# A change to a kernel

A Trainium2 kernel in raw Bass for eight cores. Each change is traced through the code before it is run; then its result is given, and at the end why.

## The inputs

The reference program's inputs, by name, type and shape, before any split over the cores:

~~~text
L0_attn_x: float32 [8, 2048, 2048]
L0_attn_Wi: float32 [128, 2048]
L0_attn_Wo: float32 [2048, 128]
L0_attn_A_log: float32 [128, 16]
L0_attn_Wb: float32 [16, 128]
L0_attn_Wc: float32 [16, 128]
L0_attn_Wdt: float32 [128, 128]
L0_attn_b_dt: float32 [128]
L0_attn_Wg: float32 [128, 2048]
L0_ffn_w_norm: float32 [2048]
L0_ffn_w_gv: float32 [16384, 2048]
L0_ffn_w_out: float32 [2048, 8192]
~~~

## The kernel

This version passes the check below. Parts that the changes do not touch are left out, as marked.

~~~python
import contextlib
import numpy as np
import concourse.bass as bass
import concourse.mybir as mybir
from concourse.bass_utils import run_bass_kernel_spmd
F32 = mybir.dt.float32
BF16 = mybir.dt.bfloat16
FP8 = mybir.dt.float8e4
FP16 = mybir.dt.float16
ALU = mybir.AluOpType
AF = mybir.ActivationFunctionType
AX = mybir.AxisListType
S = 2048
D = 2048
NSC = 128
KST = 16
H = 8192
TS = 512
NTS = S // TS
DC = D // 128
HC = H // 128
NT = S // 128
HALF = S // 2
# ... lines 24 to 30 stand in the diff
        self.n = 0
        self.items = []
        self.seen = {}
    def wait(self, *tokens):
        for tok in tokens:
            if tok is None:
                continue
            h, v = tok
            if self.seen.get(id(h), 0) >= v:
                continue
            self.seen[id(h)] = v
            self.items.append((None, h, v))
    def do(self, fn, count=True):
        if count:
            self.n += 1
        self.items.append((fn, self.h if count else None, 1))
        return (self.h, self.n)
    def dma(self, slot, fn):
        slot.n += 16
        self.items.append((fn, slot.h, 16))
        return (slot.h, slot.n)
# ... lines 52 to 63 left out
def build_program():
    nc = bass.Bass("TRN2", target_bir_lowering=False)
    st = contextlib.ExitStack()
    def din(name, shape):
        return nc.dram_tensor(name, shape, F32, kind="ExternalInput").ap()
    xq = din("xq", [NTS, 4, 128, 4 * TS])
    xn = din("xn", [NT, 128, D])
# ... lines 71 to 73 left out
    wbT = din("wbT", [NSC, KST])
    wcT = din("wcT", [NSC, KST])
    woT = din("woT", [NSC, D])
    alog = din("alog", [NSC, KST])
    bdt = din("bdt", [NSC, 1])
    wnrep = din("wnrep", [128, D])
    wgvt = din("wgvt", [HC, 2, 128, DC * 128])
    woutT = din("woutT", [HC, 128, D])
    out = nc.dram_tensor("out", [NT, 128, D], F32, kind="ExternalOutput").ap()
# ... lines 83 to 89 stand in the diff
    po = Queue(st, nc, "sPOOL")
    sp = Queue(st, nc, "sSP")
    def slot(name):
        return Slot(st, nc, name)
    def sb(stack, name, shape, dt, side="left"):
        return stack.enter_context(nc.sbuf_tensor(name, shape, dt, side=side))
    def ps(stack, name, shape, dt=F32):
        return stack.enter_context(nc.psum_tensor(name, shape, dt))
    onesf = sb(st, "onesf", [128, 128], F32)
    identf = sb(st, "identf", [128, 128], F32)
    identb = sb(st, "identb", [128, 128], BF16)
    magn = sb(st, "magn", [128, 1], F32)
    magp = sb(st, "magp", [128, 1], F32)
# ... lines 103 to 105 left out
    accg = sb(st, "accg", [128, 2 * HC], F32)
    acco = sb(st, "acco", [128, 2 * HC], F32)
    red2 = sb(st, "red2", [128, 2], F32)
    wsc = sb(st, "wsc", [128, 8], F32)
    st1 = sb(st, "st1", [128, 16 * NT], F32)
    hcl = sb(st, "hcl", [128, NT], F32)
    c1c = sb(st, "c1c", [128, NT], F32)
    c2c = sb(st, "c2c", [128, NT], F32)
    SUM, SSQ, MU, MU2, VAR, SD, RS, V1, V2, SD2, RI, GM, HM, RH, SR, SUMB = range(16)
    def col(kind, i, n=1):
# ... lines 116 to 127 stand in the diff
    rcount = [-NFRONT % RING]
    def ring_load(src):
        s = rcount[0] % RING
        rcount[0] += 1
        ap = rap[s]
        sp.wait(*rfree[s])
        tok = sp.dma(rslot[s], lambda e: e.dma_start(out=ap, in_=src))
        rfree[s] = []
        return s, ap, tok
    one = [slot(f"ld{i}") for i in range(4)]
# ... lines 138 to 145 left out
    wbc_b = sb(sB, "wbc_b", [NSC, 2 * KST], BF16, "right")
    alog_s = sb(sB, "alog_s", [NSC, KST], F32, "right")
    carry = sb(sB, "carry", [NSC, KST], F32, "right")
# ... lines 149 to 151 left out
    w_s = sb(sB, "w_s", [NSC, 2 * TS], F32, "right")
    sp2 = sb(sB, "sp2", [NSC, TS], F32, "right")
    ak = sb(sB, "ak", [NSC, 3 * TS], F32, "right")
    uk = sb(sB, "uk", [NSC, 2 * TS], F32, "right")
    stk = sb(sB, "stk", [NSC, 2 * TS], F32, "right")
# ... lines 157 to 163 stand in the diff
    wnb = sb(sA, "wnb", [128, D], F32)
    pA = contextlib.ExitStack()
    pz = ps(pA, "pz", [NSC, TS])
    pg = ps(pA, "pg", [NSC, TS])
    pb = ps(pA, "pb", [NSC, TS])
    pc = ps(pA, "pc", [NSC, TS])
    py = ps(pA, "py", [NSC, TS])
    pwo = ps(pA, "pwo", [128, 2 * TS])
    ptr = ps(pA, "ptr", [128, D // 2], BF16)
    xslot = [slot(f"xn{i}") for i in range(NX)]
    def chain(*fns):
        for f in fns:
            t = dv.do(f)
            dv.wait(t)
        return t
    t_small = None
    for ap, src in ((wdt_f[:], wdtT), (wbc_f[:, 0:KST], wbT), (wbc_f[:, KST:2 * KST], wcT),
                    (alog_s[:], alog), (bdt_s[:], bdt)):
# ... lines 182 to 184 left out
    po.wait(t_one)
# ... lines 186 to 188 left out
    po.wait(t_idf)
    t_idb = po.do(lambda e: e.tensor_copy(out=identb[:], in_=identf[:]))
    t_magp = dv.do(lambda e: e.memset(magp[:], MAGIC))
# ... lines 192 to 194 left out
    def cast_in(src, out, eng=dv):
        s, ap, tok = ring_load(src)
        eng.wait(tok)
# ... lines 198 to 204 left out
    def abs_act(n=1):
        for _ in range(n):
            i = g_next[0]
            if i >= len(g_tiles) - 2:
                return
            g_next[0] += 1
            s, ap, tok = ring_load(wgvt[g_tiles[i]])
            ac.wait(tok)
            t_absa[0] = ac.do(lambda e, ap=ap, i=i: e.activation(out=ap, in_=ap, func=AF.Abs,
                                                     accum_out=accg[:, i:i + 1]))
            rfree[s].append(t_absa[0])
    def abs_dve(n=1, keep=False):
        for _ in range(n):
# ... lines 218 to 221 left out
            s, ap, tok = ring_load(wgvt[g_tiles[i]])
            dv.wait(tok)
# ... lines 224 to 229 left out
    t_cast, t_zg, t_zb, t_gs, t_dtm, t_dt, t_w, t_sp = {}, {}, {}, {}, {}, {}, {}, {}
# ... lines 231 to 236 left out
    def zg_mm(q, c):
        pe.wait(t_cast[(q, c)], t_wib, t_wgb)
        if c == 0:
            pe.wait(t_w.get(q - 1), t_dt.get(q - 1))
# ... lines 241 to 246 left out
    def zg_out(q):
        ac.wait(t_zg[q], t_pcl.get(q - 2))
        t_zb[q] = ac.do(lambda e: e.copy(out=half(zbf, q), in_=pz[:]))
        ac.wait(t_ybf.get(q - 2))
# ... lines 251 to 253 left out
    def softplus(q):
        d = half(dt_s, q)
        ac.wait(t_dtm[q], t_small, t_akl.get(q - 2))
        ac.do(lambda e: e.activation(out=d, in_=pg[:], func=AF.Relu, bias=bdt_s[:]))
        ac.wait(t_dt.get(q - 1))
# ... lines 259 to 267 left out
    def dt_w(q):
# ... lines 269 to 271 left out
        dv.wait(t_dt[q], t_uk.get(16 * q - 17))
        t_w[q] = dv.do(lambda e: e.tensor_mul(out=half(w_s, q), in0=d, in1=pz[:]))
    NSTEP = 4 * KST
    t_ak, t_uk, t_st, t_p, t_pb, t_pc, t_y = {}, {}, {}, {}, {}, {}, {}
# ... lines 276 to 278 left out
    def emit_ak(t):
        q, k = divmod(t, KST)
        po.wait(t_na[0], t_dt[q], t_st.get(t - 3))
# ... lines 282 to 286 left out
    def emit_bc(t, dst, c, kept, after):
        q, k = divmod(t, KST)
        pe.wait(t_wbc, t_zb[q], after)
# ... lines 290 to 294 left out
    def emit_uk(t):
        q = t // KST
        dv.wait(t_pb[t], t_w[q])
        t_uk[t] = dv.do(lambda e: e.tensor_mul(out=half(uk, t), in0=half(w_s, q), in1=pb[:]))
    def scan_dve(t):
        q, k = divmod(t, KST)
        dv.wait(t_ak[t], t_uk[t], t_cy.get(t - KST), t_car)
# ... lines 302 to 306 left out
        dv.wait(t_st[t], t_pc[t], t_y.get(t - 2))
# ... lines 308 to 310 left out
    def scan_pe(t):
        q, k = divmod(t, KST)
        if t + 2 < NSTEP:
            emit_bc(t + 2, pb, 0, t_pb, t_uk[t + 1])
        if t + 1 < NSTEP:
            emit_bc(t + 1, pc, KST, t_pc, t_p[t])
        pe.wait(t_p[t], t_idf)
        if k == 0:
            pe.wait(t_ybf.get(q - 1))
        t_y[t] = pe.do(lambda e: e.matmul(py[:], identf[:], half(pk, t), start=(k == 0),
                                          stop=(k == KST - 1)))
    def y_out(q):
        dv.wait(t_y[16 * q + 15], t_gs[q], t_ysp.get(q - 1))
# ... lines 324 to 329 stand in the diff
    t_rt, t_stat, t_scl = {}, {}, {}
    t_xn, t_s1, t_sq, t_g, t_gm, t_t, t_qb, t_tr, t_ev, t_wol = {}, {}, {}, {}, {}, {}, {}, {}, {}, {}
    def rs(i):
        return res[:, (i % NX) * D:(i % NX + 1) * D]
    def qbi(i):
        return qb[:, (i % 2) * D:(i % 2 + 1) * D]
    def xload(i):
        if i < NT:
            ac.wait(t_qb.get(i - NX))
            t_xn[i] = ac.dma(xslot[i % NX], lambda e: e.dma_start(out=rs(i), in_=xn[i]))
    def wo_mm(i, h):
        q = i // 4
        pe.wait(t_ybf[q], t_wob, t_s1.get((i, 0) if h else (i - 1, 1)))
        for c in range(2):
            t_wol[(i, h)] = pe.do(lambda e, c=c: e.matmul(
                pwo[:, c * TS:(c + 1) * TS], half(ybf, q)[:, (i % 4) * 128:(i % 4 + 1) * 128],
                wo_s[:, (2 * h + c) * TS:(2 * h + c + 1) * TS], start=True, stop=True),
                count=(c == 1))
        if i % 4 == 3 and h == 1:
            t_wol[q] = t_wol[(i, h)]
    def add_res(i, h):
        r = rs(i)[:, h * 1024:(h + 1) * 1024]
        dv.wait(t_wol[(i, h)], t_xn[i])
        t_s1[(i, h)] = dv.do(lambda e: e.scalar_tensor_tensor(
            out=r, in0=pwo[:], scalar=1.0, in1=r, op0=ALU.mult, op1=ALU.add,
            accum_out=col(SUMB if h else SUM, i)))
    def square(i):
        ac.wait(t_s1[(i, 0)], t_s1[(i, 1)], t_sq.get(i - 1))
        t_sq[i] = ac.do(lambda e: e.activation(out=sqj[:], in_=rs(i), func=AF.Square,
                                               accum_out=col(SSQ, i)))
    def root(i0, k, dst, src):
        c = lambda kind: col(kind, i0, 2)
        ac.wait(t_stat[(i0, k)], t_eps)
        t_rt[(i0, k)] = ac.do(lambda e: e.activation(out=c(dst), in_=c(src), func=AF.Sqrt,
                                                     bias=epsc[:]))
# ... lines 365 to 402 left out
    def round_act(i):
        ac.wait(t_t[i], t_mag, t_tr.get((i - 2, 1)))
        t_qb[i] = ac.do(lambda e: e.activation(out=qbi(i), in_=rs(i), func=AF.Identity,
                                               bias=magn[:]))
    def trans(i, h):
        pe.wait(t_qb[i], t_idb, t_ev.get((i, 0) if h else (i - 1, 1)))
# ... lines 409 to 510 left out
    po.wait(t_wob)
# ... lines 512 to 523 left out
    for t in range(NSTEP + 16 + 6):
        q, k = divmod(t, KST)
        if t < NSTEP:
            scan_dve(t)
            scan_pe(t)
            if q + 1 < 4:
# ... lines 530 to 533 left out
                elif k == 10:
                    zg_out(q + 1)
                elif k == 11:
                    softplus(q + 1)
                elif k == 13:
# ... lines 539 to 546 stand in the diff
                y_out(q)
                wo_mm(4 * q, 0)
        elif t >= NSTEP + 8:
            abs_dve(1)
        if t == NSTEP + 3:
            dv.wait(t_ak[NSTEP - 1], t_y[NSTEP - 1], t_pc[NSTEP - 1], t_ysp[3], (dv.h, dv.n))
            sB.close()
            Ta = sb(sQ, "Ta", [128, 3 * 8 * TS], FP16, "right")
            Bop = [bops(0, Ta), None]
            tsum = bsums(0, Ta)
# ... lines 557 to 559 left out
    dv.wait(t_ev[(NT - 1, 1)], t_qb[NT - 1], t_s1[(NT - 1, 1)], t_wol[3])
    sA.close()
    Tb = sb(sQ, "Tb", [128, 3 * 8 * TS], FP16, "right")
    sA = contextlib.ExitStack()
    dg = sb(sA, "dg", [128, 2 * TS], F32)
# ... lines 565 to 567 left out
    for b in range(NTS):
# ... lines 569 to 577 left out
        pe.wait(t, t_one, t_c1[b - 2] if b >= 2 else t_uk[NSTEP - 1], t_p[NSTEP - 1])
# ... lines 579 to 590 left out
    pe.wait(t, t_one, t_s1[(NT - 1, 1)])
# ... lines 592 to 597 left out
    t_mq = chain(lambda e: e.tensor_scalar_mul(out=wsc[:, 2:3], in0=wsc[:, 0:1], scalar1=1.0 / QB),
                 lambda e: e.tensor_scalar(out=c1c[:], in0=hcl[:], scalar1=wsc[:, 2:3],
                                           scalar2=None, op0=ALU.mult))
    t_pend = [t_ev[(NT - 1, 1)], t_mq, (pe.h, pe.n), (ac.h, ac.n), t_ysp[3]]
    pA.close()
    sA.close()
    sR.close()
    sF = contextlib.ExitStack()
    Mx = sb(sF, "Mx", [128, S], F32)
    NW = 3
    wop = sb(sF, "wop", [128, NW * 7 * 1024], FP8)
    wa21 = sb(sF, "wa21", [128, 1024], FP8)
    sn = sb(sF, "sn", [128, 4 * TS], F32)
# ... lines 611 to 618 stand in the diff
    oslot = [slot(f"qs{i}") for i in range(NO)]
    hslot = [slot(f"half{i}") for i in range(NHALF)]
    hfree = [[] for _ in range(NHALF)]
    hcount = [4]
    def half_load(src):
        s = hcount[0] % NHALF
        hcount[0] += 1
        ap = ring[:, s * 1024:(s + 1) * 1024]
        sp.wait(*hfree[s])
        tok = sp.dma(hslot[s], lambda e: e.dma_start(out=ap, in_=src))
        hfree[s] = []
        return s, ap, tok
# ... lines 631 to 633 left out
    GATE, VAL = 1, 0
# ... lines 635 to 644 left out
    def tern_half(jp, h, i, src=None, eng=None):
        s, ap, tok = src or half_load(wsrc(jp, h, i))
        eng = eng or po
        eng.wait(tok, t_mq)
# ... lines 649 to 651 left out
        ac.wait(t, t_as.get("A21") if i == 2 else None, before(jp, h))
        t_A[(jp, h, i)] = ac.do(lambda e: e.activation(out=out, in_=ap, func=AF.Sign,
                                                       bias=magn[:], saturate=False))
        hfree[s].append(t_A[(jp, h, i)])
    t_as = {}
    def wsums(jp, h):
        A = lambda n: aop(jp, h, n)
        def tt(o, x, y, op):
            t_as[(jp, h, o)] = dv.do(lambda e: e.tensor_tensor(out=A(o), in0=x, in1=y, op=op,
                                                                    saturate=False))
            return t_as[(jp, h, o)]
# ... lines 663 to 667 left out
        t = tt("S2", A("S1"), A("A11"), ALU.subtract)
        dv.wait(t)
        tt("S4", A("A12"), A("S2"), ALU.subtract)
    o_abs, t_qo, t_os = {}, {}, {}
    def osrc(i):
        return woutT[i // 2][:, (i % 2) * 1024:(i % 2 + 1) * 1024]
    def abs_half(i):
        s, ap, tok = half_load(osrc(i))
        ac.wait(tok)
# ... lines 677 to 699 stand in the diff
        t = dv.do(lambda e: e.tensor_reduce(out=red2[:, 1:2], in_=acco[:], axis=AX.X, op=ALU.add))
        pe.wait(t)
        t = pe.do(lambda e: e.matmul(bank[:, 0:1], onesf[:], red2[:, 1:2], start=True, stop=True))
        dv.wait(t)
        t_so[0] = chain(lambda e: e.tensor_scalar(
            out=wsc[:, 3:4], in0=bank[:, 0:1], scalar1=1.0 / (H * D), scalar2=EPS,
            op0=ALU.mult, op1=ALU.max))
        t_rd_o[0] = t_so[0]
        t_so[0] = chain(lambda e: e.reciprocal(out=wsc[:, 4:5], in_=wsc[:, 3:4]),
# ... lines 709 to 712 left out
    CH = (("P1", PA, "A11", "B11", True), ("P7", PD, "S3", "T3", True),
# ... lines 714 to 717 left out
    t_pr, t_sn, t_x, t_y, t_e, t_u, t_us, t_ua, t_mxx = {}, {}, {}, {}, {}, {}, {}, {}, {}
# ... lines 719 to 721 left out
    def products(n, xs):
        jp, tp, h = n // 4, (n // 2) % 2, 1 - n % 2
        for x in xs:
            name, b, a, t2, first = CH[x]
            if b == PA:
                pe.wait({"P1": t_y.get(n - 2), "P6": t_sn.get((n, "p1")),
                         "P5": t_sn.get((n, "u2"))}[name])
                if name == "P1":
                    pe.wait(t_sn.get((n - 2, "u4")), t_rd_o[0])
            elif b == PD:
                pe.wait(t_red.get(0) if n == NSET - 1 else None)
                pe.wait(t_x.get(n - 2) if first else t_sn[(n, "p7")])
            else:
                pe.wait((t_x if b == PB else t_y).get(n - 2))
            pe.wait(t_A[(jp, h, A_TOK[a])] if a in A_TOK else t_as[(jp, h, a)])
            pe.wait(t_T[(tp, int(t2[1]))] if t2[0] == "T" else None)
            w, m, o = aop(jp, h, a), Bop[tp][t2], bank(h, b)
            for k in range(8):
                t_pr[(n, name)] = pe.do(lambda e, k=k, w=w, m=m, o=o, first=first: e.matmul(
                    o, w[:, k * 128:(k + 1) * 128], m[:, k * TS:(k + 1) * TS],
                    start=(first and k == 0), stop=(k == 7), skip_group_check=not first),
                    count=(k == 7))
            if n == 4 * (HC // 4) - 1 and x == 2:
                mean_o(bank(GATE, PC))
        if tp == 1 and xs[-1] == 6:
            t_setend[(jp, h)] = t_pr[(n, "P5")]
    SN = {"p1": (0, "P1", PA), "u2": (1, "P6", PA), "u4": (2, "P5", PA), "p7": (3, "P7", PD)}
    def snap(n, name):
        h = 1 - n % 2
        i, prod, b = SN[name]
        ac.wait(t_pr[(n, prod)], (t_x if i < 2 else t_y).get(n - 1))
# ... lines 753 to 760 left out
    def combine(n, v):
        h, p, snv, sgv, uv, m, q = parts(n, v)
        o = sgv if h == GATE else uv
        if v == 0:
            dv.wait(t_pr[(n, "P2")], t_pr[(n, "P4")], t_sn[(n, "p1")], t_sn[(n, "u2")])
        else:
            dv.wait(t_pr[(n, "P3")], t_pr[(n, "P5")], t_sn[(n, "p7")], t_sn[(n, "u4")])
        dv.wait(t_mxx.get((n - 1, v)) if h == GATE else t_us.get(m - NU))
# ... lines 769 to 786 left out
    def through(n, v):
# ... lines 788 to 791 left out
        else:
            jp = n // 4
            ac.wait(t_u[m])
            t_us[m] = ac.dma(uslot[m % NU], lambda e: e.dma_start(
                out=u_sp[4 * q:4 * q + 4, jp].rearrange("t p w -> p t w"),
                in_=uv.rearrange("p (t w) -> p t w", t=4)))
            t_ua[m] = ac.do(lambda e: e.activation(out=sgv, in_=uv, func=AF.Abs))
    def largest(n, v):
        h, p, snv, sgv, uv, m, q = parts(n, v)
        o = Mx[:, q * TS:(q + 1) * TS].rearrange("p (t w) -> p t w", t=4)
        a = sgv.rearrange("p (t j w) -> p j t w", j=2, t=4)
        dv.wait(t_ua[m], t_mx0, t_mxx.get((n - 4, v)))
# ... lines 804 to 821 stand in the diff
        pe.wait(*(t_mxx[(n, v)] for n in (NSET - 3 + 2 * g,) for v in (0, 1)),
                t_x[NSET - 3 + 2 * g], t_y[NSET - 3 + 2 * g])
        for i in range(8):
            t_tr2[g] = pe.do(lambda e, i=i: e.transpose(
                bank2(h, 0)[:, i * 128:(i + 1) * 128],
                Mx[:, (8 * g + i) * 128:(8 * g + i + 1) * 128], identf[:]), count=(i == 7))
        dv.wait(t_tr2[g])
        t_red[g] = dv.do(lambda e: e.tensor_reduce(
            out=hcl[:, 8 * g:8 * g + 8].rearrange("p (t w) -> p t w", w=1),
            in_=bank2(h, 0).rearrange("p (t w) -> p t w", t=8), axis=AX.X, op=ALU.max))
# ... lines 832 to 834 left out
    def stage_scales(g):
        s = slice(8 * g, 8 * g + 8)
        c = lambda kind: col(kind, 8 * g, 8)
        dv.wait(t_red[g])
        t_sc[g] = chain(
            lambda e: e.tensor_mul(out=c2c[:, s], in0=hcl[:, s], in1=c1c[:, s]),
            lambda e: e.tensor_scalar_max(out=c2c[:, s], in0=c2c[:, s], scalar1=EPS),
            lambda e: e.reciprocal(out=hcl[:, s], in_=c2c[:, s]),
            lambda e: e.scalar_tensor_tensor(out=hcl[:, s], in0=hcl[:, s], scalar=QB,
                                             in1=c1c[:, s], op0=ALU.mult, op1=ALU.mult),
            lambda e: e.tensor_scalar(out=c2c[:, s], in0=c2c[:, s], scalar1=wsc[:, 5:6],
                                      scalar2=None, op0=ALU.mult),
            lambda e: e.tensor_scalar_mul(out=c(V1), in0=c(RS), scalar1=2.0),
            lambda e: e.scalar_tensor_tensor(out=c(V2), in0=c(MU), scalar=-1.0, in1=c(V1),
                                             op0=ALU.mult, op1=ALU.mult),
# ... lines 850 to 860 stand in the diff
            pe.wait(t_dgs[(g, k)], t_red[g], t_x[NSET - 2 + g], t_y[NSET - 2 + g])
            o = bank2(h, 2 - 2 * k)
# ... lines 863 to 869 stand in the diff
                    out=s2b[:, 2 * g * TS:2 * (g + 1) * TS], in_=o))
            else:
# ... lines 872 to 966 stand in the diff
                  dv if i % 2 == 0 else po)
    wsums(0, GATE)
    NSET = 2 * HC
    n_o = [0, 0]
    def job(n, i):
        jp, s = divmod(n, 4)
        if s in (0, 2) or jp == HC // 2 - 1:
            if jp < HC // 4:
# ... lines 975 to 981 left out
    for n in range(NSET):
# ... lines 983 to 1013 left out
        snap(n, "u2")
        if n == 0:
            tern_half(0, VAL, 3)
            t_mx0 = po.do(lambda e: e.memset(Mx[:], 0.0))
            wsums(0, VAL)
        if n == 0:
            job(n, 0)
        job(n, 1)
        job(n, 2)
        job(n, 3)
# ... lines 1024 to 1095 stand in the diff
    blk = st.enter_context(nc.Block())
    blk.tensor(pe.emit)
    blk.vector(dv.emit)
    blk.scalar(ac.emit)
    blk.gpsimd(po.emit)
    blk.sync(sp.emit)
# ... lines 1102 to 1133 left out
~~~

## The check

Each version is built for the chip and then run in the instruction-level simulator with its race detector on. The run must end, and the outputs must be finite and agree with the reference within bounds. A version can fail by a data race, a semaphore race, a deadlock, NaN or inf, wrong values, a read of memory that it has not written, or a refusal by the build. The simulator fills memory that was never written with NaN and refuses most reads of bytes that still belong to an earlier tile.

## Change 1, to the kernel above

~~~diff
--- before.py
+++ after.py
@@ -24,7 +24,7 @@
 EPS = 1e-5
 QB = 127.0
 MAGIC = 12582912.0
-RING = 5
+RING = 4
 class Queue:
     def __init__(self, stack, nc, name):
         self.h = stack.enter_context(nc.semaphore(name))
@@ -83,7 +83,8 @@
     u_sp = nc.dram_tensor("u_sp", [NT, HC // 2, 128, 256], F32, kind="Internal").ap()
     y_sp = nc.dram_tensor("y_sp", [NSC, S], F32, kind="Internal").ap()
     wo_sp = nc.dram_tensor("wo_sp", [NSC, D], BF16, kind="Internal").ap()
-    qo_sp = nc.dram_tensor("qo_sp", [HC, 128, D // 2], BF16, kind="Internal").ap()
+    wq_sp = nc.dram_tensor("wq_sp", [2, 4, 128, 8 * 7 * 256], BF16, kind="Internal").ap()
+    r_sp = nc.dram_tensor("r_sp", [NT, 128, D // 2], F32, kind="Internal").ap()
     pe = Queue(st, nc, "sPE")
     dv = Queue(st, nc, "sDVE")
     ac = Queue(st, nc, "sACT")
@@ -116,12 +117,12 @@
         return st1[:, kind * NT + i:kind * NT + i + n]
     sQ = contextlib.ExitStack()
     q1 = sb(sQ, "q1", [128, NTS * DC * TS], FP16)
-    NHALF = 5
+    NHALF = 4
     ring = sb(sQ, "ring", [128, NHALF * 1024], F32)
     sR = contextlib.ExitStack()
-    ringb = sb(sR, "ringb", [128, 3 * 2048], F32)
+    ringb = sb(sR, "ringb", [128, 2 * 2048], F32)
     rap = [ring[:, 0:2048], ring[:, 2048:4096]] + [ringb[:, i * 2048:(i + 1) * 2048]
-                                                   for i in range(3)]
+                                                   for i in range(2)]
     rslot = [slot(f"ring{i}") for i in range(RING)]
     rfree = [[] for _ in range(RING)]
     NFRONT = 2 + 16 + 1 + 2 * HC - 2
@@ -157,7 +158,7 @@
     pk = sb(sB, "pk", [NSC, 2 * TS], F32, "right")
     yf = sb(sB, "yf", [NSC, TS], F32, "right")
     ybf = sb(sA, "ybf", [NSC, 2 * TS], BF16)
-    NX = 3
+    NX = 4
     res = sb(sA, "res", [128, NX * D], F32)
     qb = sb(sA, "qb", [128, 2 * D], BF16)
     sqj = sb(sA, "sqj", [128, D], BF16)
@@ -324,6 +325,7 @@
         t_yf[q] = dv.do(lambda e: e.tensor_mul(out=yf[:], in0=py[:], in1=half(gsil, q)))
         dv.wait(t_yf[q], t_wol.get(q - 2))
         t_ybf[q] = dv.do(lambda e: e.tensor_copy(out=half(ybf, q), in_=yf[:]))
+    def y_store(q):
         po.wait(t_yf[q])
         t_ysp[q] = po.dma(one[2], lambda e: e.dma_start(
             out=y_sp[:, q * TS:(q + 1) * TS], in_=yf[:]))
@@ -539,8 +541,10 @@
                     dt_w(q + 1)
         if t + 2 < NSTEP:
             emit_ak(t + 2)
+        if t % KST == 1 and 0 < q <= 4:
+            y_store(q - 1)
+        abs_act(2 if t < NSTEP and t % 4 == 3 else 1)
         roots(t)
-        abs_act(2 if t < NSTEP and t % 4 == 3 else 1)
         tiles(t)
         if t < NSTEP:
             if k == KST - 1:
@@ -611,8 +615,8 @@
     sg = sb(sF, "sg", [128, 4 * TS], F32)
     NU = 3
     ub = sb(sF, "ub", [128, NU * 2 * TS], F32)
-    NO = 4
-    qo_t = sb(sF, "qo_t", [128, NO * 1024], FP8)
+    NO = 2
+    qo_t = sb(sF, "qo_t", [128, NO * 7 * TS], FP8)
     pF = contextlib.ExitStack()
     pvg = ps(pF, "pvg", [128, 8 * TS])
     uslot = [slot(f"us{i}") for i in range(NU)]
@@ -677,23 +681,32 @@
         o_abs[i] = ac.do(lambda e: e.activation(out=ap, in_=ap, func=AF.Abs,
                                                 accum_out=acco[:, i:i + 1]))
         hfree[s].append(o_abs[i])
-    def tern_o(i):
-        s, ap, tok = half_load(osrc(i))
+    def tern_o(k):
+        p, r = divmod(k, 2)
+        dp, j = divmod(p, HC // 2)
+        s, ap, tok = half_load(osrc(2 * (j + r * HC // 2) + dp))
         ac.wait(tok, t_so[0], t_magp)
         t = ac.do(lambda e: e.activation(out=ap, in_=ap, func=AF.Identity, scale=wsc[:, 4:5],
                                          bias=magp[:]))
-        if i >= 1:
-            store_o(i - 1)
-        ac.wait(t, t_os.get(i - NO))
-        t_qo[i] = ac.do(lambda e: e.activation(out=qo_t[:, (i % NO) * 1024:(i % NO + 1) * 1024],
-                                               in_=ap, func=AF.Sign, bias=magn[:],
-                                               saturate=False))
-        hfree[s].append(t_qo[i])
-    def store_o(i):
-        ac.wait(t_qo[i])
-        t_os[i] = ac.dma(oslot[i % NO], lambda e: e.dma_start(
-            out=qo_sp[i // 2][:, (i % 2) * 512:(i % 2 + 1) * 512],
-            in_=qo_t[:, (i % NO) * 1024:(i % NO + 1) * 1024].bitcast(BF16)))
+        ac.wait(t, t_os.get(p - NO))
+        tile = qo_t[:, (p % NO) * 7 * TS:(p % NO + 1) * 7 * TS]
+        t_qo[k] = ac.do(lambda e: e.activation(out=tile[:, r * 1024:(r + 1) * 1024], in_=ap,
+                                               func=AF.Sign, bias=magn[:], saturate=False))
+        hfree[s].append(t_qo[k])
+        if r == 1:
+            b = lambda i: tile[:, i * TS:(i + 1) * TS]
+            tt = lambda o, u, v: po.do(lambda e: e.tensor_tensor(
+                out=b(o), in0=b(u), in1=b(v), op=ALU.subtract, saturate=False))
+            po.wait(t_qo[k - 1], t_qo[k])
+            t1 = tt(4, 1, 0)
+            t3 = tt(6, 3, 1)
+            po.wait(t1)
+            t2 = tt(5, 3, 4)
+            po.wait(t2, t3)
+            po.wait(tt(1, 2, 5))
+            t_os[p] = po.dma(oslot[p % NO], lambda e: e.dma_start(
+                out=wq_sp[dp, j // 8][:, (j % 8) * 1792:(j % 8 + 1) * 1792],
+                in_=tile.bitcast(BF16)))
     t_so = [None]
     def mean_o(bank):
         dv.wait(o_abs[2 * HC - 1])
@@ -804,18 +817,29 @@
         t = dv.do(lambda e: e.tensor_max(out=o, in0=a[:, 0], in1=o))
         dv.wait(t)
         t_mxx[(n, v)] = dv.do(lambda e: e.tensor_max(out=o, in0=a[:, 1], in1=o))
+    GB = 8 * 7 * TS
     qoa = q1[:].bitcast(FP8)
+    wgr = [qoa[:, 0:GB], qoa[:, 32768:32768 + GB], None, None]
+    yr = qoa[:, GB:32768].bitcast(BF16)
+    uu = qoa[:, 32768 + GB:65536].bitcast(F32)
     s2b = c1b
-    yr, wo2 = ring[:, 3072:4096].bitcast(BF16), ring[:, 4096:5120].bitcast(BF16)
-    ta32 = Ta[:, 0:4 * D].bitcast(F32)
-    dg2 = ta32[:, D:2 * D]
-    q2c = ([Ta[:, 4 * D + k * 1024:4 * D + (k + 1) * 1024].bitcast(BF16) for k in range(4)] +
-           [Tb[:, k * 1024:(k + 1) * 1024].bitcast(BF16) for k in range(12)])
-    qslot = [slot(f"qo{i}") for i in range(16)]
-    stslot = [slot(f"ust{i}") for i in range(3)]
+    aops = [Ta[:, 0:7 * 1024], Tb[:, 0:7 * 1024]]
+    wo2 = Ta[:, 7168:8192].bitcast(BF16)
+    y32 = Ta[:, 8192:12288].bitcast(F32)
+    sqd = Tb[:, 7168:8192].bitcast(BF16)
+    lts = [None, Tb[:, 8192:12288].bitcast(F32)]
+    dg2 = [Ta[:, 0:4096].bitcast(F32), lts[1]]
+    wslot = [slot(f"wq{i}") for i in range(8)]
+    stslot = [slot(f"ust{i}") for i in range(4)]
     ltslot = [slot(f"lnt{i}") for i in range(2)]
+    rhslot = slot("rh")
+    wo2slot = slot("wo2")
     otslot = [slot(f"out{i}") for i in range(2)]
-    t_qo_in, t_ust, t_q2, t_mm2, t_lnt, t_out, t_r2, t_rd = {}, {}, {}, {}, {}, {}, {}, {}
+    ohslot = slot("outh")
+    NG = 64
+    t_row = [None]
+    t_w, t_ust, t_mul, t_add, t_A2, t_pd, t_fr = {}, {}, {}, {}, {}, {}, {}
+    t_lt, t_r, t_sq2, t_lst, t_rh, t_wo2, t_Y = {}, {}, {}, {}, {}, {}, {}
     t_red, t_tr2, t_sc, t_dgs, t_rows, t_s2b, t_yr = {}, {}, {}, {}, {}, {}, {}
     t_y0 = [None]
     def stage_max(g, h):
@@ -850,11 +874,12 @@
             lambda e: e.reciprocal(out=c(HM), in_=c2c[:, s]),
             lambda e: e.tensor_mul(out=c(HM), in0=c(HM), in1=c(V1)))
     def stage_diags(g):
-        dv.wait(t_sc[g], t_rows.get(0), t_pr[(NSET - 3, "P5")])
+        dv.wait(t_sc[g], t_rows.get(0), t_pr[(NSET - (3 if g == 0 else 1), "P5")])
+        dg = dg2[g]
         for k, ap in enumerate((hcl, col(HM, 0, NT))):
             for i in range(8):
                 t_dgs[(g, k)] = dv.do(lambda e, i=i, k=k, ap=ap: e.tensor_scalar(
-                    out=dg2[:, (8 * k + i) * 128:(8 * k + i + 1) * 128], in0=identf[:],
+                    out=dg[:, (8 * k + i) * 128:(8 * k + i + 1) * 128], in0=identf[:],
                     scalar1=ap[:, 8 * g + i:8 * g + i + 1], scalar2=None, op0=ALU.mult))
     def stage_rows(g, h):
         for k in (0, 1):
@@ -863,7 +888,7 @@
             for b in range(2):
                 t = t_rows[g] = pe.do(lambda e, b=b, o=o, k=k: e.matmul(
                     o[:, b * TS:(b + 1) * TS], onesf[:],
-                    dg2[:, (2 * k + b) * TS:(2 * k + b + 1) * TS], start=True, stop=True))
+                    dg2[0][:, (2 * k + b) * TS:(2 * k + b + 1) * TS], start=True, stop=True))
             if k == 0:
                 ac.wait(t, t_e[(NSET - 2, 0)], t_e[(NSET - 2, 1)])
                 t_s2b[g] = ac.do(lambda e, o=o: e.copy(
@@ -872,95 +897,268 @@
                 dv.wait(t, t_y0[0])
                 t_yr[g] = dv.do(lambda e, o=o: e.tensor_mul(
                     out=yr[:, 2 * g * TS:2 * (g + 1) * TS],
-                    in0=ta32[:, 2 * g * TS:2 * (g + 1) * TS], in1=o))
+                    in0=y32[:, 2 * g * TS:2 * (g + 1) * TS], in1=o))
     def first_loads():
         for f in hfree:
             sp.wait(*f)
-        sp.wait(t_pr[(NSET - 3, "P5")], *(t_os[i] for i in range(2 * HC - NO, 2 * HC)))
-        t_y0[0] = sp.dma(one[3], lambda e: e.dma_start(out=ta32[:, 0:S], in_=y_sp))
-        t_y0[0] = sp.dma(one[3], lambda e: e.dma_start(out=wo2, in_=wo_sp))
-        for b in range(4):
-            load_qo(b)
-    def load_u(i, c):
-        m = 8 * i + c
-        if m == 0:
+        sp.wait(t_pr[(NSET - 3, "P5")], *(t_os[p] for p in range(HC - NO, HC)))
+        t_y0[0] = sp.dma(one[3], lambda e: e.dma_start(out=y32, in_=y_sp))
+        load_wo2(0)
+        load_u(0)
+        load_w(0, 0)
+    def load_wo2(dp):
+        t_wo2[dp] = sp.dma(wo2slot, lambda e: e.dma_start(out=wo2,
+                                                         in_=wo_sp[:, dp * 1024:(dp + 1) * 1024]))
+    def load_w(dp, g):
+        for h in range(2):
+            t_w[(dp, g, h)] = sp.dma(wslot[2 * g + h], lambda e, h=h: e.dma_start(
+                out=wgr[g][:, h * GB // 2:(h + 1) * GB // 2].bitcast(BF16),
+                in_=wq_sp[dp, g][:, h * GB // 4:(h + 1) * GB // 4]))
+    def split(G):
+        return G // 32, (G // 4) % 8, G % 4
+    PARTS = ((0, 0), (0, 1), (1, 0), (1, 1))
+    AOPS = {"A11": 0, "A12": 1, "A22": 2, "A21": 3, "S1": 3, "S2": 4, "S3": 5, "S4": 6}
+    USER = {"A11": "P1", "A12": "P2", "A22": "P4", "A21": "P5", "S2": "P6", "S3": "P7", "S4": "P3"}
+    def a2(G, name):
+        c = AOPS[name] * 1024
+        return aops[G % 2][:, c:c + 1024]
+    def load_u(G):
+        if G >= NG:
+            return
+        dp, v, g = split(G)
+        if G == 0:
             sp.wait(*(t_us[k] for k in range(NSET - 2 - NU, NSET - 2)))
-        sp.wait(t_q2.get(m - 3))
-        t_ust[m] = sp.dma(stslot[m % 3], lambda e: e.dma_start(
-            out=ring[:, (m % 3) * 1024:(m % 3 + 1) * 1024].rearrange("p (j w) -> p j w", j=4),
-            in_=u_sp[i, 4 * c:4 * c + 4].rearrange("j p w -> p j w")))
-    def load_qo(b):
-        if b == 4:
-            sp.wait(t_pr[(NSET - 1, "P5")])
-        o = (qoa if b < 8 else qob)[:, b % 8 * 4 * D:(b % 8 + 1) * 4 * D]
-        t_qo_in[b] = sp.dma(qslot[b], lambda e: e.dma_start(
-            out=o.bitcast(BF16).rearrange("p (j w) -> p j w", j=4),
-            in_=qo_sp[4 * b:4 * b + 4].rearrange("j p w -> p j w")))
-    def quant(i, c):
-        m = 8 * i + c
-        uc = ring[:, (m % 3) * 1024:(m % 3 + 1) * 1024]
-        u3 = uc.rearrange("p (j w) -> p j w", j=8)
-        sc = s2b[:, i * 128:(i + 1) * 128].rearrange("p (j w) -> p j w", j=1).broadcast_to(
-            (128, 8, 128))
-        dv.wait(t_ust[m], t_s2b[i // 8])
-        t = dv.do(lambda e: e.tensor_tensor(out=u3, in0=u3, in1=sc, op=ALU.mult))
-        dv.wait(t, t_mm2.get(i - 2), t_pr[(NSET - (3 if m < 4 else 1), "P5")])
-        t_q2[m] = dv.do(lambda e: e.tensor_scalar(
-            out=q2c[(i % 2) * 8 + c], in0=uc, scalar1=MAGIC, scalar2=-MAGIC, op0=ALU.add,
-            op1=ALU.add))
-    def po_(i):
-        return pvg[:, (i % 2) * D:(i % 2 + 1) * D]
-    def lt(i):
-        return ta32[:, (i % 2) * D:(i % 2 + 1) * D]
-    def mm2_begin(i):
-        pe.wait(t_rd.get(i - 2), t_yr[i // 8], t_s2b[i // 8], t_y0[0],
-                t_yr.get(1), t_s2b.get(1))
-        for b in range(4):
-            pe.do(lambda e, b=b: e.matmul(
-                po_(i)[:, b * TS:(b + 1) * TS], yr[:, i * 128:(i + 1) * 128],
-                wo2[:, b * TS:(b + 1) * TS], start=True, stop=False), count=False)
-    def mm2(i, c):
-        pe.wait(t_q2[8 * i + c])
-        for j in range(8 * c, 8 * c + 8):
-            if i == 0 and j % 4 == 0:
-                pe.wait(t_qo_in[j // 4])
-            w = (qoa if j < HC // 2 else qob)[:, j % (HC // 2) * D:(j % (HC // 2) + 1) * D]
-            for b in range(4):
-                t = pe.do(lambda e, j=j, b=b, w=w: e.matmul(
-                    po_(i)[:, b * TS:(b + 1) * TS],
-                    q2c[(i % 2) * 8 + c][:, j % 8 * 128:(j % 8 + 1) * 128],
-                    w[:, b * TS:(b + 1) * TS],
-                    start=False, stop=(j == HC - 1)), count=(j == HC - 1 and b == 3))
-        t_mm2[i] = t
-    def load_ln(i):
-        sp.wait(t_out.get(i - 2), t_yr[1])
-        t = sp.dma(ltslot[i % 2], lambda e: e.dma_start(out=lt(i), in_=xn[i]))
-        ac.wait(t)
-        t_lnt[i] = ac.do(lambda e: e.activation(out=lt(i), in_=lt(i), func=AF.Identity,
-                                                scale=col(V1, i), bias=col(V2, i)))
-    def finish(i):
-        dv.wait(t_mm2[i], t_lnt[i])
-        t_r2[i] = dv.do(lambda e: e.scalar_tensor_tensor(
-            out=lt(i), in0=po_(i), scalar=c2c[:, i:i + 1], in1=lt(i), op0=ALU.mult, op1=ALU.add,
-            accum_out=col(SUM, i)))
-        ac.wait(t_r2[i])
-        t_rd[i] = ac.do(lambda e: e.activation(out=po_(i), in_=lt(i), func=AF.Square,
-                                               accum_out=col(SSQ, i)))
-        c = lambda k: col(k, i)
-        dv.wait(t_r2[i])
-        chain(lambda e: e.tensor_scalar_mul(out=c(MU), in0=c(SUM), scalar1=1.0 / D),
+        if G == 16:
+            sp.wait(*(t_us[k] for k in range(NSET - NU, NSET)))
+        for k, (a, b) in enumerate(PARTS):
+            sp.wait(t_A2.get((G - 1, k)))
+            t_ust[(G, k)] = sp.dma(stslot[k], lambda e, k=k, a=a, b=b: e.dma_start(
+                out=ring[:, k * 1024:(k + 1) * 1024].rearrange("p (j w) -> p j w", j=4),
+                in_=u_sp[2 * v + a, 4 * (4 * b + g):4 * (4 * b + g) + 4].rearrange(
+                    "j p w -> p j w")))
+    def mult(G):
+        if G >= NG:
+            return
+        dp, v, g = split(G)
+        for k, (a, b) in enumerate(PARTS):
+            i = 2 * v + a
+            u3 = ring[:, k * 1024:(k + 1) * 1024].rearrange("p (j w) -> p j w", j=8)
+            sc = s2b[:, i * 128:(i + 1) * 128].rearrange("p (j w) -> p j w", j=1).broadcast_to(
+                (128, 8, 128))
+            dv.wait(t_ust[(G, k)], t_s2b[0 if i < 8 else 2 + (i - 8) // 4])
+            t_mul[(G, k)] = dv.do(lambda e, u3=u3, sc=sc: e.tensor_tensor(
+                out=u3, in0=u3, in1=sc, op=ALU.mult))
+    def rounds(G):
+        if G >= NG:
+            return
+        for k in range(4):
+            uc = ring[:, k * 1024:(k + 1) * 1024]
+            ac.wait(t_mul[(G, k)], t_magp)
+            t_add[(G, k)] = ac.do(lambda e, uc=uc: e.activation(
+                out=uc, in_=uc, func=AF.Identity, bias=magp[:]))
+        for k, (a, b) in enumerate(PARTS):
+            name = f"A{a + 1}{b + 1}"
+            uc = ring[:, k * 1024:(k + 1) * 1024]
+            ac.wait(t_add[(G, k)], t_pd.get((G - 2, USER[name])), t_A2.get((G - 2, "S4")),
+                    t_rows[0] if G == 0 else t_pr[(NSET - 1, "P5")] if G == 1 else None)
+            t_A2[(G, k)] = t_A2[(G, name)] = ac.do(lambda e, uc=uc, name=name: e.activation(
+                out=a2(G, name), in_=uc, func=AF.Identity, bias=magn[:]))
+    def asums(G):
+        if G >= NG:
+            return
+        def tt(o, x, y, op):
+            dv.wait(t_pd.get((G - 2, USER.get(o, "P5"))))
+            t_A2[(G, o)] = dv.do(lambda e: e.tensor_tensor(out=a2(G, o), in0=a2(G, x),
+                                                           in1=a2(G, y), op=op))
+            return t_A2[(G, o)]
+        dv.wait(*(t_A2[(G, k)] for k in range(4)))
+        t = tt("S3", "A11", "A21", ALU.subtract)
+        dv.wait(t)
+        t = tt("S1", "A21", "A22", ALU.add)
+        dv.wait(t)
+        t = tt("S2", "S1", "A11", ALU.subtract)
+        dv.wait(t)
+        tt("S4", "A12", "S2", ALU.subtract)
+    def prep(G):
+        mult(G)
+        rounds(G)
+        asums(G)
+    SEQ = (("P1", "A11", 0), ("P2", "A12", 2), ("P6", "S2", 5), ("P7", "S3", 6), ("P5", "S1", 4),
+           ("P4", "A22", 1), ("P3", "S4", 3))
+    YB = {"P2": (0, 0), "P3": (0, 1), "P4": (1, 0), "Y": (1, 1)}
+    BK = {"P1": 0, "P2": 1, "P6": 2, "P7": 3, "P5": 4, "P4": 5, "P3": 6, "Y": 7}
+    def bk2(name):
+        return pvg[:, BK[name] * TS:(BK[name] + 1) * TS]
+    def wo_y(G, name, stop):
+        dp, v, g = split(G)
+        a, b = YB[name]
+        i = 2 * v + a
+        pe.wait(t_yr[0 if i < 8 else 2 + (i - 8) // 4], t_wo2[dp], t_fr.get((G // 4 - 1, name)),
+                t_row[0] if name == "Y" else None)
+        t_Y[(G, name)] = pe.do(lambda e: e.matmul(bk2(name), yr[:, i * 128:(i + 1) * 128],
+                                                  wo2[:, b * TS:(b + 1) * TS], start=True,
+                                                  stop=stop))
+    def group(G):
+        dp, v, g = split(G)
+        if G == 0:
+            pe.wait(t_s2b[0], t_yr[0])
+        for n, (name, an, w) in enumerate(SEQ):
+            pe.wait(t_A2[(G, an)])
+            if g == 0:
+                pe.wait(t_fr.get((G // 4 - 1, name)))
+                if G == 0 and n == 4:
+                    pe.wait(t_x[NSET - 1], t_y[NSET - 1])
+                if name in YB:
+                    wo_y(G, name, False)
+            for j in range(8):
+                if v == 0 and j % 4 == 0:
+                    pe.wait(t_w[(dp, g, j // 4)])
+                o = (j * 7 + w) * TS
+                t_pd[(G, name)] = pe.do(lambda e, j=j, o=o, an=an, name=name: e.matmul(
+                    bk2(name), a2(G, an)[:, j * 128:(j + 1) * 128], wgr[g][:, o:o + TS],
+                    start=(g == 0 and j == 0 and name not in YB), stop=(g == 3 and j == 7)),
+                    count=(j == 7))
+        if g == 3:
+            wo_y(G, "Y", True)
+    def ltap(v, a, b=None):
+        o = lts[v % 2]
+        return o[:, a * 1024:(a + 1) * 1024] if b is None else \
+            o[:, a * 1024 + b * TS:a * 1024 + (b + 1) * TS]
+    def load_lt(V):
+        dp, v = divmod(V, 8)
+        sp.wait(t_lst.get(V - 2))
+        for a in range(2):
+            i = 2 * v + a
+            t = sp.dma(ltslot[V % 2], lambda e, a=a, i=i: e.dma_start(
+                out=ltap(V, a), in_=xn[i][:, dp * 1024:(dp + 1) * 1024]))
+        t_lt[V] = t
+    def scale_lt(V):
+        v = V % 8
+        for a in range(2):
+            i = 2 * v + a
+            ac.wait(t_lt[V])
+            t_lt[(V, a)] = ac.do(lambda e, a=a, i=i: e.activation(
+                out=ltap(V, a), in_=ltap(V, a), func=AF.Identity, scale=col(V1, i),
+                bias=col(V2, i)))
+    def combos(V):
+        dp, v = divmod(V, 8)
+        G = 4 * V + 3
+        u2, u3 = uu[:, 0:TS], uu[:, TS:2 * TS]
+        def add(a, b, src, tok, last=False):
+            i = 2 * v + a
+            dv.wait(tok, t_lt[(V, a)], t_r.get((V, a, b)))
+            kw = {"accum_out": accg[:, (2 * dp + b) * 16 + i:(2 * dp + b) * 16 + i + 1]} if last else {}
+            t_r[(V, a, b)] = dv.do(lambda e: e.scalar_tensor_tensor(
+                out=ltap(V, a, b), in0=src, scalar=c2c[:, i:i + 1], in1=ltap(V, a, b),
+                op0=ALU.mult, op1=ALU.add, **kw))
+            return t_r[(V, a, b)]
+        def tt(o, x, y, *toks):
+            dv.wait(*toks)
+            t = dv.do(lambda e: e.tensor_add(out=o, in0=x, in1=y))
+            dv.wait(t)
+            return t
+        pd = lambda name: t_pd[(G, name)]
+        fr = lambda name, t: t_fr.__setitem__((V, name), t)
+        add(0, 0, bk2("P1"), pd("P1"))
+        fr("P2", add(0, 0, bk2("P2"), pd("P2"), True))
+        t_c = ac_copy(V, u3)
+        t = tt(u2, bk2("P6"), u3, pd("P6"), t_c)
+        fr("P1", t)
+        fr("P6", t)
+        fr("P7", tt(u3, bk2("P7"), u2, pd("P7")))
+        tt(u2, bk2("P5"), u2, pd("P5"))
+        add(1, 1, u3, None)
+        fr("P5", add(1, 1, bk2("P5"), pd("P5")))
+        fr("P4", add(1, 0, bk2("P4"), pd("P4")))
+        add(1, 0, u3, None, True)
+        fr("P3", add(0, 1, bk2("P3"), pd("P3")))
+        add(0, 1, u2, None, True)
+        fr("Y", add(1, 1, bk2("Y"), t_Y[(G, "Y")], True))
+    def ac_copy(V, o):
+        ac.wait(t_pd[(4 * V + 3, "P1")], t_r.get((V - 1, 1, 0)))
+        t = t_fr[(V, "P1c")] = ac.do(lambda e: e.copy(out=o, in_=bk2("P1")))
+        return t
+    def squares(V):
+        dp, v = divmod(V, 8)
+        for a in range(2):
+            i = 2 * v + a
+            ac.wait(t_r[(V, a, 0)], t_r[(V, a, 1)], t_sq2.get((V, 0)), t_sq2.get((V - 1, 1)))
+            t_sq2[(V, a)] = ac.do(lambda e, a=a, i=i: e.activation(
+                out=sqd, in_=ltap(V, a), func=AF.Square,
+                accum_out=acco[:, 16 * dp + i:16 * dp + i + 1]))
+        if dp == 0:
+            for a in range(2):
+                po.wait(t_r[(V, a, 0)], t_r[(V, a, 1)], t_sq2[(V, 1)])
+                t_lst[V] = po.dma(otslot[V % 2], lambda e, a=a: e.dma_start(
+                    out=r_sp[2 * v + a], in_=ltap(V, a)))
+    def load_rh(V):
+        v = V % 8
+        sp.wait(t_rh.get(("out", V - 1)), t_yr[3], t_lst[6], t_lst[7])
+        for a in range(2):
+            t_rh[V] = sp.dma(rhslot, lambda e, a=a: e.dma_start(
+                out=y32[:, a * 1024:(a + 1) * 1024], in_=r_sp[2 * v + a]))
+    def normal(V):
+        v = V % 8
+        i = 2 * v
+        c = lambda k: col(k, i, 2)
+        ag = lambda k: accg[:, k * 16 + i:k * 16 + i + 2]
+        dv.wait(t_r[(V, 0, 0)], t_r[(V, 1, 1)], t_r[(V, 0, 1)], t_r[(V, 1, 0)])
+        chain(lambda e: e.tensor_add(out=c(SUM), in0=ag(0), in1=ag(1)),
+              lambda e: e.tensor_add(out=c(SUM), in0=c(SUM), in1=ag(2)),
+              lambda e: e.tensor_add(out=c(SUM), in0=c(SUM), in1=ag(3)),
+              lambda e: e.tensor_scalar_mul(out=c(MU), in0=c(SUM), scalar1=1.0 / D),
               lambda e: e.tensor_mul(out=c(MU2), in0=c(MU), in1=c(MU)))
-        dv.wait(t_rd[i])
-        t = chain(lambda e: e.scalar_tensor_tensor(out=c(VAR), in0=c(SSQ), scalar=1.0 / D,
+        dv.wait(t_sq2[(V, 0)], t_sq2[(V, 1)], t_sq2[(V - 8, 1)])
+        t = chain(lambda e: e.tensor_add(out=c(SSQ), in0=acco[:, i:i + 2],
+                                         in1=acco[:, 16 + i:18 + i]),
+                  lambda e: e.scalar_tensor_tensor(out=c(VAR), in0=c(SSQ), scalar=1.0 / D,
                                                    in1=c(MU2), op0=ALU.mult, op1=ALU.subtract))
         ac.wait(t)
         t = ac.do(lambda e: e.activation(out=c(SD), in_=c(VAR), func=AF.Sqrt, bias=epsc[:]))
         dv.wait(t)
-        chain(lambda e: e.reciprocal(out=c(RS), in_=c(SD)))
-        t = dv.do(lambda e: e.tensor_scalar(out=lt(i), in0=lt(i), scalar1=c(MU), scalar2=c(RS),
-                                            op0=ALU.subtract, op1=ALU.mult))
-        po.wait(t)
-        t_out[i] = po.dma(otslot[i % 2], lambda e: e.dma_start(out=out[i], in_=lt(i)))
+        t = chain(lambda e: e.reciprocal(out=c(RS), in_=c(SD)),
+                  lambda e: e.scalar_tensor_tensor(out=c(RI), in0=c(MU), scalar=-1.0, in1=c(RS),
+                                                   op0=ALU.mult, op1=ALU.mult))
+        for a in range(2):
+            rh = y32[:, a * 1024:(a + 1) * 1024]
+            ac.wait(t, t_rh[V])
+            th = ac.do(lambda e, a=a, rh=rh: e.activation(
+                out=rh, in_=rh, func=AF.Identity, scale=col(RS, i + a), bias=col(RI, i + a)))
+            tl = dv.do(lambda e, a=a: e.tensor_scalar(
+                out=ltap(V, a), in0=ltap(V, a), scalar1=col(RS, i + a), scalar2=col(RI, i + a),
+                op0=ALU.mult, op1=ALU.add))
+            po.wait(th)
+            t_rh[("out", V)] = po.dma(ohslot, lambda e, a=a, rh=rh: e.dma_start(
+                out=out[i + a][:, 0:1024], in_=rh))
+            po.wait(tl)
+            t_lst[V] = po.dma(otslot[V % 2], lambda e, a=a: e.dma_start(
+                out=out[i + a][:, 1024:2048], in_=ltap(V, a)))
+    def late_max(b):
+        pe.wait(*(t_mxx[(NSET - 1, v)] for v in (0, 1)), t_x[NSET - 1], t_y[NSET - 1],
+                t_red.get(("late", b - 1)))
+        for i in range(4):
+            t = pe.do(lambda e, i=i: e.transpose(
+                bk2("Y")[:, i * 128:(i + 1) * 128],
+                Mx[:, (8 + 4 * b + i) * 128:(8 + 4 * b + i + 1) * 128], identf[:]),
+                count=(i == 3))
+        t_tr2[1] = t
+        dv.wait(t)
+        t_red[1] = t_red[("late", b)] = dv.do(lambda e: e.tensor_reduce(
+            out=hcl[:, 8 + 4 * b:12 + 4 * b].rearrange("p (t w) -> p t w", w=1),
+            in_=bk2("Y").rearrange("p (t w) -> p t w", t=4), axis=AX.X, op=ALU.max))
+    def late_row(k, b, after):
+        pe.wait(t_dgs[(1, k)], after, t_fr.get((0, "Y")))
+        t = t_rows[1] = pe.do(lambda e: e.matmul(
+            bk2("Y"), onesf[:], dg2[1][:, (2 * k + b) * TS:(2 * k + b + 1) * TS], start=True,
+            stop=True))
+        s = slice((2 + b) * TS, (3 + b) * TS)
+        if k == 0:
+            ac.wait(t)
+            t_s2b[2 + b] = ac.do(lambda e: e.copy(out=s2b[:, s], in_=bk2("Y")))
+            return t_s2b[2 + b]
+        dv.wait(t, t_y0[0])
+        t_yr[2 + b] = dv.do(lambda e: e.tensor_mul(out=yr[:, s], in0=y32[:, s], in1=bk2("Y")))
+        return t_yr[2 + b]
     for i in (0, 2, 1, 3):
         s, ap, tok = w_tok[(i // 2, GATE)]
         tern_half(0, GATE, i, (2 * s + i % 2, ap[:, (i % 2) * 1024:(i % 2 + 1) * 1024], tok),
@@ -1024,72 +1222,95 @@
         if n >= 1 and n % 2 == 0:
             largest(n - 1, 0)
         if n == NSET - 2:
-            store_o(2 * HC - 1)
             largest(n - 1, 1)
             first_loads()
         products(n, [4])
         if n == NSET - 2:
             stage_max(0, VAL)
         if n == NSET - 1:
+            products(n, [5])
             stage_rows(0, GATE)
-            for c in range(2):
-                load_u(0, c)
-                quant(0, c)
-            load_u(0, 2)
+            prep(0)
         combine(n, 0)
         if n == NSET - 2:
             stage_scales(0)
         elif n >= 1 and n % 2 == 0:
             largest(n - 1, 1)
-        products(n, [5, 6])
+        products(n, [5, 6] if n < NSET - 1 else [6])
         snap(n, "u4")
     combine(NSET - 1, 1)
     through(NSET - 1, 0)
     through(NSET - 1, 1)
     largest(NSET - 1, 0)
     largest(NSET - 1, 1)
-    for b in (4, 5):
-        load_qo(b)
-    load_u(0, 3)
-    for b in (6, 7):
-        load_qo(b)
-    quant(0, 2)
-    quant(0, 3)
-    mm2_begin(0)
-    mm2(0, 0)
-    mm2(0, 1)
-    stage_max(1, VAL)
-    t_bnd = [t_tr2[1], (dv.h, dv.n), (ac.h, ac.n), (po.h, po.n)]
+    sp.wait(t_pr[(NSET - 1, "P5")])
+    load_w(0, 1)
+    load_u(1)
+    t_bnd = [(dv.h, dv.n), (ac.h, ac.n), (po.h, po.n)]
     t_bnd += [t_us[m] for m in range(NSET - NU, NSET)]
-    t_bnd += [t_os[i] for i in range(2 * HC - NO, 2 * HC)]
+    mult(1)
+    rounds(1)
+    group(0)
+    late_max(0)
+    asums(1)
     sF.close()
     s2 = contextlib.ExitStack()
-    qob = sb(s2, "qob", [128, HC // 2 * D], FP8)
+    lts[0] = sb(s2, "lt0", [128, D], F32)
+    qob = sb(s2, "qob", [128, 2 * GB], FP8)
+    wgr[2], wgr[3] = qob[:, 0:GB], qob[:, GB:2 * GB]
     sp.wait(*t_bnd)
+    load_w(0, 2)
+    load_u(2)
+    mult(2)
+    rounds(2)
+    group(1)
+    late_max(1)
+    asums(2)
     stage_scales(1)
     stage_diags(1)
-    for c in range(4, 8):
-        load_u(0, c)
-        load_qo(2 * c)
-        load_qo(2 * c + 1)
-        quant(0, c)
-        mm2(0, c - 2)
-        if c == 5:
-            stage_rows(1, VAL)
-    mm2(0, 6)
-    mm2(0, 7)
-    for i in range(NT):
-        if i:
-            mm2_begin(i)
-            for c in range(8):
-                mm2(i, c)
-        load_ln(i)
-        if i + 1 < NT:
-            for c in range(8):
-                load_u(i + 1, c)
-                quant(i + 1, c)
-        finish(i)
-    sp.wait(t_out[NT - 1], t_out[NT - 2])
+    load_w(0, 3)
+    load_u(3)
+    sp.wait(t_red[1])
+    load_lt(0)
+    scale_lt(0)
+    mult(3)
+    rounds(3)
+    group(2)
+    asums(3)
+    t_row[0] = late_row(0, 0, None)
+    for G in range(3, NG):
+        dp, v, g = split(G)
+        V = G // 4
+        load_u(G + 1)
+        if g == 1 and V > 1:
+            load_lt(V)
+        if g == 1 and dp == 1:
+            load_rh(V)
+        group(G)
+        if v == 7 and dp == 0:
+            sp.wait(t_pd[(G, "P3")])
+            load_w(1, g)
+            if g == 3:
+                sp.wait(t_Y[(G, "Y")])
+                load_wo2(1)
+        mult(G + 1)
+        rounds(G + 1)
+        if g == 3:
+            combos(V)
+        asums(G + 1)
+        if g == 3:
+            squares(V)
+            if dp == 1:
+                normal(V)
+        if g == 2 and V > 1:
+            scale_lt(V)
+        if 4 <= G < 7:
+            t_row[0] = late_row((G - 3) // 2, (G - 3) % 2, t_row[0])
+        if G == 6:
+            sp.wait(t_row[0])
+            load_lt(1)
+            scale_lt(1)
+    sp.wait(t_lst[15], t_lst[14], t_rh[("out", 15)])
     s2.close()
     pF.close()
     sQ.close()
~~~

### Trace

1. Hunks in order.
- `RING` 5→4, `NHALF` 5→4, `ringb` 3→2 slots: `rap`, `rslot`, `hslot`.
- DRAM: `qo_sp` replaced by `wq_sp` [2,4,128,14336] and `r_sp`.
- `NX` 3→4: `res`, `xslot`.
- `y_store` split from `y_out`, called at `t % 16 == 1`; `abs_act` moved before `roots`.
- `NO` 4→2; `qo_t` 4096→7168 bytes.
- `tern_o`: two Sign halves per tile, four FP8 subtractions and the store on Pool (`oslot`).
- New views in `q1` (`wgr`, `yr`, `uu`), `Ta`, `Tb`; new slots.
- `stage_diags`, `stage_rows` use `dg2[g]`, `y32`.
- Second stage rewritten: `load_w`, `load_u`, `mult`, `rounds`, `asums`, `group`, `combos`, `ac_copy`, `squares`, `normal`, `late_max`, `late_row`; PSUM banks 0–7 of `pvg` by `BK`.
- Tail: `lt0`, `qob`, loop over G = 3..63.

2. Rings. NFRONT = 2+16+1+128−2 = 145; −145 % 4 = 3, so the count reaches 148 and the last two loads take slots 0 and 1, inside `ring`. `hcount = [4]` now gives half 0, whose `hfree` the first `tern_half` loop fills. The front callers (409–510) are left out.

3. `y_store(q-1)` runs at t = 17, 33, 49, 65; t = 81 has q = 5 and is skipped. `y_out(q)` at k = 15 finds `t_ysp.get(q - 1)` set, and `t_ysp[3]` exists at t = 67. Closed.

4. Space. `res` +8192 against `ring` −4096 and `ringb` −8192. `qo_t` +3072 against −4096. `lt0` 8192 + `qob` 57344 = 65536, the old `qob` size. No growth. Views with GB = 28672: `yr` bytes 28672..32768 = 2048 bf16; `uu` 61440..65536 = 1024 f32; `y32` 4096 fp16 = 2048 f32; `wo2` 1024 bf16. All fit.

5. `tern_o`. k = 0,1: p = 0, rows j = 0 and 32, dp = 0; k = 127: p = 63, dp = 1, j = 31, `osrc(127)`. Blocks b0..b3 = B11, B12, B21, B22. b4 = B12−B11, b6 = B22−B12, b5 = B22−b4, b1 = B21−b5 = −T4. The overwrite of b1 waits `t2, t3`; `t1` was waited earlier. Tile reuse waits `t_os.get(p - NO)`. 3584 bytes = 1792 bf16 matches the slice. Whether Pool takes FP8 `tensor_tensor`, the Trainium skill does not say; this stays open as a possible refusal.

6. Algebra. `SEQ` pairs A11·b0, A12·b2, S2·b5, S3·b6, S1·b4, A22·b1, S4·b3. `combos` forms u2 = P1+P6, u3 = u2+P7, u2 += P5; (0,0) = P1+P2, (1,1) = u3+P5+Y, (1,0) = P4+u3, (0,1) = P3+u2. With the sign folded into b1 this is the Winograd form. `load_u` part b reads `u_sp` rows 4(4b+g).., chunks 32b+8g.., matching j + 32r in group g. Each DVE op has one PSUM input. Each product owns one bank, and `start` falls on its first matmul (`wo_y` for P2, P3, P4). No value fault found.

7. Aliases in SBUF. `aops[0]` covers `dg2[0]`: `rounds(0)` waits `t_rows[0]`. `aops[1]` in `Tb`: `rounds(1)` waits `t_pr[(NSET - 1, "P5")]`, as do `stage_diags(1)` and `load_w(0, 1)`. `lt0` opens where `Mx` stood: `sp.wait(t_red[1])` after `late_max(1)` precedes `load_lt(0)`. `lts[1]` is `dg2[1]`: `sp.wait(t_row[0])` at G = 6 is `t_yr[3]`, behind the last `late_row` matmul. `load_rh` over `y32` waits `t_yr[3]` and the previous `ohslot` pair. `load_w(1, g)` waits P3 of G = 28+g, the last matmul on `wgr[g]`; the Trainium skill, "TensorE: Matmul & The Clock Gate", states that matmuls end in program order. These close.

8. Semaphores. `ltslot`, `otslot`, `rhslot`, `ohslot` each carry two DMAs a round, and only the second token (a multiple of 32) is waited on. The next pair is issued behind that wait: `load_lt(V)` waits `t_lst.get(V - 2)`, and the stores of V follow `t_r` of V. `stslot[k]` reloads after `t_A2[(G-1, k)]`. No mixed count is waited on.

9. Banks at G = 0. `bank` is left out. `group(0)` waits `t_s2b[0], t_yr[0]` for banks 0–3 and `t_x[NSET-1], t_y[NSET-1]` at n = 4 for bank 4 on; the removed code ran `stage_max(1, VAL)` while `po_(0)` held banks 0–3, which agrees with that split. Bank 7 order: `late_max(0)`, `late_max(1)` (waits `("late", 0)`), `late_row(0,0)` (via `t_dgs`, `t_sc[1]`, `t_red[1]`), Y of G = 3 (waits `t_row[0]`), then rows (0,1), (1,0), (1,1) at G = 4, 5, 6, chained by `after` and `t_fr[(0,"Y")]`. Every hand-over has a wait, and none points forward into a cycle.

10. Bank 0 in `combos(0)`, G = 3. Two engines read it.
- DVE: `add(0, 0, bk2("P1"), pd("P1"))`, waiting `pd("P1")`, `t_lt[(0,0)]` and an unset `t_r`.
- ACT: `e.copy(out=o, in_=bk2("P1"))`, behind `ac.wait(t_pd[(4 * V + 3, "P1")], t_r.get((V - 1, 1, 0)))`; the second token is None at V = 0.

Does an earlier ACT wait place the copy after the DVE read? ACT's preceding work is `rounds(4)`. Its DVE tokens are `t_mul[(4, k)]`, `t_magp` and `t_A2[(2, "S4")]`, all issued before `combos`. The chain through PE ends at `t_pd[(3,"P1")]`, which precedes both reads. Does the DVE read follow the copy? `t_c` is first waited on in `tt(u2, bk2("P6"), u3, pd("P6"), t_c)`, two instructions after the read. `t_lt[(0,0)]` is an ACT token from before the copy. For V = 7 and V = 15 the token `t_r[(V-1,1,0)]` belongs to the previous round and covers only the reuse of `u3`. Both reads span all 128 partitions of bank 0 and are released by the same matmul. The Trainium skill, "PSUM — Partial Sum Buffer", states that a ScalarE read and a VectorE read of one bank and quadrant collide, reads against reads included, with wrong data as a result. The pair is unordered in all 16 rounds.

11. Remainder. `fr("P1", t)` follows `t_c` and the waited first `add`, so the next PE write to bank 0 is safe. `normal` waits both `t_sq2` before `tl` overwrites `ltap`; `accg` indices (2dp+b)·16+i run 0..63 and are all written before `ag(k)` reads them. The final wait covers `t_lst[14]`, `t_lst[15]` and the last `ohslot` pair.

12. Weighing. The FP8 subtraction on Pool would be met first, at build, but nothing printed shows it illegal. The missing order on bank 0 holds on every schedule and first appears at `combos(0)`, G = 3. The forecast is a PSUM bank conflict between `ac_copy` and the first `add`; a pass would need that read pair to go unflagged.

Verdict before the run: it fails with a data race (chance of passing: 30 in 100).

### Result

The version failed with a data race.

~~~text
PsumBankConflict: PSUM bank conflict (core 0): Activation READ(pvg) and the earlier DVE READ(pvg) both use PSUM bank 0, partitions 0-31, and nothing orders them: the earlier instruction is DVE instruction #1640 and engine Activation is only synchronized with DVE instructions through #1639.
Prior Instruction I-16753 : DVE TensorScalarPtr out=[dt.float32@lt0_set:[[2048, 128], [1, 512]]] in=[dt.float32@pvg_set:[[4096, 128], [1, 512]], dt.float32@c2c_set:[[16, 128], [1, 1]], dt.float32@lt0_set:[[2048, 128], [1, 512]]] op0=AluOpType.mult reverse0=False op1=AluOpType.add reverse1=False apply_transpose=False is_tensor_scalar_addr=False is_scalar_tensor_tensor=True is_tensor_tensor_scan=False negate_second_output=False  update:S[sDVE]++1
Current Instruction I-22434 : ACT TensorCopy out=[dt.float32@q1_set+15872:[[16384, 128], [1, 512]]] in=[dt.float32@pvg_set:[[4096, 128], [1, 512]]]  update:S[sACT]++1
~~~

## Trying a fix

Step 10 found this fault: DVE #1640 is the first `add` of `combos(0)`, reading `pvg` bank 0 into `lt0`; the ACT TensorCopy is `ac_copy`. Activation is synchronized only through #1639, so the copy needs that first `add`'s token, before the key is reused for P2.

~~~diff
--- before.py
+++ after.py
@@ -1060,7 +1060,7 @@
         pd = lambda name: t_pd[(G, name)]
         fr = lambda name, t: t_fr.__setitem__((V, name), t)
-        add(0, 0, bk2("P1"), pd("P1"))
+        t_first = add(0, 0, bk2("P1"), pd("P1"))
         fr("P2", add(0, 0, bk2("P2"), pd("P2"), True))
-        t_c = ac_copy(V, u3)
+        t_c = ac_copy(V, u3, t_first)
         t = tt(u2, bk2("P6"), u3, pd("P6"), t_c)
         fr("P1", t)
@@ -1075,6 +1075,6 @@
         add(0, 1, u2, None, True)
         fr("Y", add(1, 1, bk2("Y"), t_Y[(G, "Y")], True))
-    def ac_copy(V, o):
-        ac.wait(t_pd[(4 * V + 3, "P1")], t_r.get((V - 1, 1, 0)))
+    def ac_copy(V, o, after):
+        ac.wait(t_pd[(4 * V + 3, "P1")], t_r.get((V - 1, 1, 0)), after)
         t = t_fr[(V, "P1c")] = ac.do(lambda e: e.copy(out=o, in_=bk2("P1")))
         return t
~~~

In all 16 rounds the copy now starts after the first DVE read of bank 0 has completed. That read needs only `pd("P1")` and `t_lt[(V, 0)]`, whose ACT work precedes the copy, and DVE waits for `t_c` only later, so no cycle arises. Space and DMA counts stay the same. PE is still held by `fr("P1", t)`. The remaining risk is a fault later in the second stage, which the first run never reached. Chance of passing: 77 in 100.

The patched version passed the check.

The run confirms that waiting for the first `add` closes the conflict, and no further fault was reported; the patched version was not run on a chip. The patch cures the fault. It gives up only the overlap of the two bank 0 reads, which was the fault itself, and keeps the whole change. No other place to mend shows in `combos`: its other `pvg` banks are read by DVE alone.

## Why change 1 failed

The rule comes from the Trainium skill, "PSUM — Partial Sum Buffer": two engines may not touch one bank and quadrant at once, even when both only read. Nothing protected these lines before the change, since `combos` and `ac_copy` are new.

A chip would be harmed whenever the two reads overlap: that page measured error status 1004 and mostly wrong read data. This kernel was not run on a chip.

The trace in hindsight. Step 10 decided it and holds. One slip stands in step 6: "Each DVE op has one PSUM input". In fact `add(1, 1, u3, None)`, `add(1, 0, u3, None, True)` and `add(0, 1, u2, None, True)` have none, so the true count is at most one.

The doubt of step 5 is settled for the build: the FP8 subtractions on Pool were accepted, and the patched version keeps them (chip: not run). Step 2 rested on left-out callers. Step 9 inferred the bank split without `bank`. The patched version leaves both places unchanged, so the simulator accepts them.

To carry over. When a change gives one PSUM result two consumers on ScalarE and VectorE, check that one waits on the other, or that one reads an SBUF copy. A shared wait on the producing matmul does not order them. The same holds for any two accesses by different engines to one bank and quadrant, whatever columns they use: overlapping in time, they collide, even when both are reads.
